# A change to a kernel

A Trainium2 kernel in raw Bass. Each change is traced through the code before it is run; then its result is given, and at the end why.

## The kernel

This version passes the check below. Parts that the changes do not touch are left out, as marked.

~~~python
from contextlib import ExitStack
import concourse.bass as bass
from concourse import mybir
ALU = mybir.AluOpType
ACT = mybir.ActivationFunctionType
F32 = mybir.dt.float32
BF16 = mybir.dt.bfloat16
FP8 = mybir.dt.float8e4
U8 = mybir.dt.uint8
P = 128
N = 1024
F = 128
NT = N // P
HALF = 512
BLK = 5
PAT = 1 << BLK
NBLK = -(-P // BLK)
PADDED = NBLK * BLK
PARTS = 3
CODE = PARTS * PAT
NO_EDGE = -1.0e10
D1 = 64
PAIRS = P // 2
QUADS = 4
GROUPS = PAIRS // QUADS
RSLOTS = 4
NO_ATT = -1.0e22
EPS = 1e-5
def wait_apart(eng, sem, value, ready):
    eng.wait_ge(sem, value)
    eng.sem_inc(ready, 1)
EXP_AT, PROBS_AT, ATTEND_AT = 6, 10, 13
TABLES_AT = (16, 20)
ROW_MAX_AT = 4
SCORES_FROM = 6
TABLE_AT = 4
def hidden_place(t, c):
    return (2 * (t * QUADS + c) + 1) * NBLK // (2 * PAIRS)
def score_place(t, h):
    return max(SCORES_FROM + t, hidden_place(t, QUADS - 1) + 3 + h)
SCORES = [(t, h) for t in range(GROUPS) for h in range(2)]
# ... lines 42 to 53 left out
PRE = 3
UNITS = NBLK + 3
ALONE = PRE + UNITS * NT + 2
RING = (UNITS + 1) * NT + 2
LOOKS = NBLK * NT
BESIDE = LOOKS + NT
SPLIT = [(0, 16), (16, NBLK)]
TILE_GROUPS = NT * GROUPS
SLOTS = 3
LAG = 2
HOTS = 4
AFTER_TABLES = NBLK - 1 - TABLES_AT[1] + 1
# ... lines 66 to 114 left out
    slot = (start + at) % SLOTS
# ... lines 116 to 146 left out
def graph_layers_0_1(nc, B, x, adj, w1, w2, a_col, code_w, pat_bias, at_d, x2_d):
    with ExitStack() as ctx:
        def sb(name, shape, dt=F32):
            return ctx.enter_context(nc.sbuf_tensor(name, shape, dt))
        def sem(name):
            return ctx.enter_context(nc.semaphore(name))
        def psum(name):
            return ctx.enter_context(nc.psum_tensor(name, [P, N], F32))
# ... lines 155 to 170 left out
        ident = sb("ident0", [P, P])
# ... lines 172 to 176 left out
        stats = sb("stats", [P, 2, NT, 6])
        mv = sb("mv", [P, 2, NT, 2])
        rstd = sb("rstd", [P, 2, NT])
        power = sb("power", [P, NT])
# ... lines 181 to 198 left out
        adj_loaded, x_loaded, x_kept = sem("adj_loaded"), sem("x_loaded"), sem("x_kept")
# ... lines 200 to 276 left out
            def load_adj(half, b, it):
                pool.dma_start(adj_sb[:, bass.ds(half * NT + it, 1), :],
                               adj[bass.ds(b, 1), bass.ds(it * P, P), :].rearrange("o p j -> p o j")
                               ).then_inc(adj_loaded, 16)
# ... lines 281 to 292 left out
            def rsqrt(i, n):
                wait_apart(pool, norm_aggr[i], n + 1, pool_passed)
                pool.tensor_scalar(rstd[:, i, :], mv[:, i, :, 1], EPS, None, ALU.add).then_inc(norm_eps[i], 1)
                wait_apart(pool, norm_eps[i], n + 1, pool_passed)
                pool.tensor_tensor(rstd[:, i, :], rstd[:, i, :], power[:, :], ALU.pow).then_inc(norm_rstd[i], 1)
# ... lines 298 to 405 left out
            def copy_turned(b0, b1, it, known, pos):
                if known >= 2:
                    act.wait_ge(look_full, att_number(b0, b1, it - 1, known - 1) + 1)
                act.wait_ge(unit_full, before(b0, b1, it, known) + (pos + 1))
                ring = ring_of(known, b0, b1, "probs")
                act.activation(prT[:, :, :], ring[:, :].rearrange("p (t i) -> p t i", t=NT),
                               ACT.Copy).then_inc(unit_free, 1)
# ... lines 413 to 621 left out
            def measure(i, n, z):
                for t in range(NT):
                    op = dve.bn_stats(stats[:, i, t, :], z[:, t, :])
                op.then_inc(norm_stats[i], 1)
                wait_apart(dve, norm_stats[i], n + 1, dve_passed)
                for t in range(NT):
                    op = dve.bn_aggr(mv[:, i, t, :], stats[:, i, t, :])
                op.then_inc(norm_aggr[i], 1)
            def normalise(i, n, z, dst):
                dve.wait_ge(norm_rstd[i], n + 1)
                for t in range(NT):
                    op = dve.tensor_scalar(dst[:, t, :], z[:, t, :], mv[:, i, t, 0:1], rstd[:, i, t:t + 1],
                                           ALU.subtract, ALU.mult)
                return op
# ... lines 636 to 738 left out
def code_constants():
# ... lines 740 to 748 left out
    return weights.reshape(P, NBLK, CODE), np.tile(1 - bits, PARTS).reshape(CODE, 1)
def graph_layers_2_3(nc, B, adj, at_d, x2_d, W2, b2, g2, be2, W3, b3, g3, be3, out):
    L2, L3 = W2.shape[1], W3.shape[1]
    PAIRED = B // 2
    with ExitStack() as ctx:
        def sb(name, shape, dt=F32):
            return ctx.enter_context(nc.sbuf_tensor(name, shape, dt))
        def sem(name):
            return ctx.enter_context(nc.semaphore(name))
        def sems(name):
            return [sem(f"{name}{q}") for q in range(2)]
        ps_h = ctx.enter_context(nc.psum_tensor("ps_h", [P, 2, N], F32))
        ps_g = ctx.enter_context(nc.psum_tensor("ps_g", [P, 2, N], F32))
        h2 = sb("h2", [P, B, N])
        affine = sb("affine", [P, 2])
        ident = sb("ident1", [P, P])
        power = sb("power1", [P, NT])
        hT = sb("hT", [P, 2, N])
        hw = sb("hw", [P, 2, PARTS, N], BF16)
        rest = sb("rest", [P, 2, N])
        x2_in = sb("x2_in", [P, 2, N])
        w2_sb = sb("w2_all", [P, L2, F])
        w3_sb = sb("w3_all", [P, L3, F])
        b2_sb, g2_sb, be2_sb = sb("b2_sb", [P, L2]), sb("g2_sb", [P, L2]), sb("be2_sb", [P, L2])
        b3_sb, g3_sb, be3_sb = (sb(n, [P, L3, F]) for n in ("b3_sb", "g3_sb", "be3_sb"))
        params_loaded = sem("params_loaded")
        ident_zero = sem("ident_zero")
        built = sem("built")
        passed = {e: sem(f"passed_{e}") for e in ("act", "dve", "pool", "pe")}
        affine_done = sem("affine_done")
        layer_2(nc, ctx, locals())
        layer_3(nc, ctx, locals())
def layer_2(nc, outer, v):
    B, L2, PAIRED = v["B"], v["L2"], v["PAIRED"]
    ps_h, ps_g, h2, affine, ident, power = (v[n] for n in ("ps_h", "ps_g", "h2", "affine", "ident", "power"))
    hT, hw, rest, x2_in = (v[n] for n in ("hT", "hw", "rest", "x2_in"))
    w2_sb, w3_sb, b2_sb, g2_sb, be2_sb = (v[n] for n in ("w2_sb", "w3_sb", "b2_sb", "g2_sb", "be2_sb"))
    at_d, x2_d, passed = v["at_d"], v["x2_d"], v["passed"]
    params_loaded, ident_zero, built, affine_done = (v[n] for n in ("params_loaded", "ident_zero", "built", "affine_done"))
    loads = [(w2_sb, v["W2"]), (w3_sb, v["W3"]), (b2_sb, v["b2"]), (g2_sb, v["g2"]), (be2_sb, v["be2"]),
             (v["b3_sb"], v["b3"]), (v["g3_sb"], v["g3"]), (v["be3_sb"], v["be3"])]
    with ExitStack() as ctx:
        def sb(name, shape, dt=F32):
            return ctx.enter_context(nc.sbuf_tensor(name, shape, dt))
        def sem(name):
            return ctx.enter_context(nc.semaphore(name))
        at = sb("at", [P, 2, NT, N], FP8)
        stats = sb("bn_st", [P, 2 * B, 6])
        mv = sb("bn_mv", [P, 2])
        rstd = sb("bn_rstd", [P, 1])
# ... lines 799 to 803 left out
        hin_done, hw_done, high_done = sem("hin_done"), sem("hw_done"), sem("high_done")
        rest_done, mid_done, split_done = sem("rest_done"), sem("mid_done"), sem("split_done")
        sum_done, relu_done = sem("sum_done"), sem("relu_done")
# ... lines 807 to 809 left out
        def pipelined(eng, l, first, ahead, behind):
            ahead(l, first, 0)
            with eng.Fori(0, PAIRED - 1) as i:
                for q in range(2):
                    ahead(l, i * 2 + q + 1, 1 - q)
                    behind(l, i * 2 + q, q)
            ahead(l, B - 1, 1)
            behind(l, B - 2, 0)
            behind(l, B - 1, 1)
# ... lines 819 to 847 left out
        def _(pool):
            pool.memset(ident[:, :], 0.0).then_inc(ident_zero, 1)
            pool.memset(power[:, :], -0.5).then_inc(built, 1)
            pool.wait_ge(ident_zero, 1)
            pool.affine_select(out=ident[:, :], in_=ident[:, :], compare_op=ALU.not_equal, fill=1.0,
                               base=0, pattern=[[-1, P]], channel_multiplier=1).then_inc(built, 1)
            pool.wait_ge(built, 2)
            with pool.Fori(0, L2) as l:
                wait_apart(pool, bn_aggr_done, l + 1, passed["pool"])
                pool.tensor_scalar(rstd[:, :], mv[:, 1:2], EPS, None, ALU.add).then_inc(bn_eps_added, 1)
                wait_apart(pool, bn_eps_added, l + 1, passed["pool"])
                pool.tensor_tensor(rstd[:, :], rstd[:, :], power[:, 0:1], ALU.pow).then_inc(bn_rstd_done, 1)
        @block.tensor
        def _(pe):
            pe.wait_ge(built, 2)
            pe.wait_ge(params_loaded, 16 * len(loads))
            def turn_x2(b, q):
                pe.wait_ge(x2_in_loaded[q], (b - q) * 8 + 16)
                for t in range(NT):
                    mm = pe.transpose(ps_h[:, q, t * P:(t + 1) * P], x2_in[:, q, t * F:(t + 1) * F], ident[:, :])
                mm.then_inc(x2_turned, 1)
            for q in range(2):
                turn_x2(q, q)
            with pe.Fori(1, PAIRED) as i:
                for q in range(2):
                    pe.wait_ge(x2_copied, i * 2 + q - 1)
                    turn_x2(i * 2 + q, q)
            def project(l, b, q):
                pe.wait_ge(hin_done, l * B + b + 1)
                for t in range(NT):
                    mm = pe.matmul(ps_h[:, q, t * P:(t + 1) * P], hT[:, q, t * P:(t + 1) * P],
                                   w2_sb[:, bass.ds(l, 1), :].rearrange("p o f -> p (o f)"),
                                   start=True, stop=True)
                mm.then_inc(hw_done, 1)
            def neighbours(l, b, q):
                wait_apart(pe, split_done, l * B + b + 1, passed["pe"])
                wait_apart(pe, at_loaded[q], l * (8 * B) + (b - q) * 8 + 16, passed["pe"])
                for k in range(NT):
                    for part in range(PARTS):
                        for h in range(2):
                            mm = pe.matmul(ps_g[:, q, h * HALF:(h + 1) * HALF], hw[:, q, part, k * P:(k + 1) * P],
                                           at[:, q, h * NT // 2:(h + 1) * NT // 2, k * P:(k + 1) * P],
                                           start=(k, part) == (0, 0), stop=(k, part) == (NT - 1, PARTS - 1))
                mm.then_inc(sum_done, 1)
            with pe.Fori(0, L2) as l:
                pipelined(pe, l, 0, project, neighbours)
        @block.scalar
        def _(act):
            act.wait_ge(x2_copied, B)
            act.wait_ge(params_loaded, 16 * len(loads))
            def row(b):
                return h2[:, bass.ds(b, 1), :].rearrange("p o n -> p (o n)")
            def enter(l, b, q):
                act.activation(hT[:, q, :], row(b), ACT.Identity, bias=affine[:, 1:2],
                               scale=affine[:, 0:1]).then_inc(hin_done, 1)
                act.wait_ge(hw_done, l * B + b + 1)
                act.activation(hw[:, q, 0, :], ps_h[:, q, :], ACT.Copy).then_inc(high_done, 1)
            def leave(l, b, q):
                wait_apart(act, sum_done, l * B + b + 1, passed["act"])
                act.activation(row(b), ps_g[:, q, :], ACT.Relu, bias=b2_sb[:, bass.ds(l, 1)]
                               ).then_inc(relu_done, 1)
            with act.Fori(0, L2) as l:
                act.wait_ge(affine_done, l + 1)
                pipelined(act, l, 0, enter, leave)
# ... lines 912 to 923 left out
            def split(l, b, q):
                s = l * B + b + 1
                dve.wait_ge(high_done, s)
                dve.tensor_tensor(rest[:, q, :], ps_h[:, q, :], hw[:, q, 0, :], ALU.subtract).then_inc(rest_done, 1)
                dve.wait_ge(rest_done, s)
                dve.tensor_copy(hw[:, q, 1, :], rest[:, q, :]).then_inc(mid_done, 1)
                dve.wait_ge(mid_done, s)
                dve.tensor_tensor(hw[:, q, 2, :], rest[:, q, :], hw[:, q, 1, :], ALU.subtract).then_inc(split_done, 1)
            def measure(l, b, q):
                dve.wait_ge(relu_done, l * B + b + 1)
                for h in range(2):
                    op = dve.bn_stats(stats[:, bass.ds(b * 2 + h, 1), :].rearrange("p o s -> p (o s)"),
                                      h2[:, bass.ds(b, 1), h * HALF:(h + 1) * HALF].rearrange("p o n -> p (o n)"))
                op.then_inc(bn_stats_done, 1)
# ... lines 938 to 948 left out
def layer_3(nc, outer, v):
    B, L2, L3, PAIRED = v["B"], v["L2"], v["L3"], v["PAIRED"]
    ps_h, ps_g, h2, affine, ident, power = (v[n] for n in ("ps_h", "ps_g", "h2", "affine", "ident", "power"))
    hT, hw, rest, x2_in = (v[n] for n in ("hT", "hw", "rest", "x2_in"))
    w3_sb, b3_sb, g3_sb, be3_sb = (v[n] for n in ("w3_sb", "b3_sb", "g3_sb", "be3_sb"))
    adj, x2_d, out, passed = v["adj"], v["x2_d"], v["out"], v["passed"]
    built, affine_done = v["built"], v["affine_done"]
    STAGES = L3 + 2
    with ExitStack() as ctx:
        def sb(name, shape, dt=F32):
            return ctx.enter_context(nc.sbuf_tensor(name, shape, dt))
        def sem(name):
            return ctx.enter_context(nc.semaphore(name))
        def sems(name):
            return [sem(f"l3_{name}{q}") for q in range(2)]
        adj_in = [sb(f"adj_in{q}", [P, NT, N], BF16) for q in range(2)]
        x3 = sb("x3", [P, 2, N])
        h = sb("h", [P, 2, N])
        hb = sb("hb", [P, 2, N])
        z = sb("z3", [P, 2, N])
        res = sb("res", [P, 2, N])
        stats = sb("st3", [P, 2, NT, 6])
        mv = sb("mv3", [P, 2, NT, 2])
        rstd = sb("rstd3", [P, 2, NT])
        adj_loaded, x2_loaded = sems("adj_loaded"), sems("x2_loaded")
        y_done, y_turned = sems("y_done"), sems("y_turned")
        z_done, st_done, mv_done = sems("z_done"), sems("st_done"), sems("mv_done")
        eps_done, rstd_done, norm_done = sems("eps_done"), sems("rstd_done"), sems("norm_done")
        scaled, shifted = sems("scaled"), sems("shifted")
        h_done, h_turned, hT_done = sems("h_done"), sems("h_turned"), sems("hT_done")
        hb_done = sems("hb_done")
        hw_done, high_done = sems("hw_done"), sems("high_done")
        rest_done, mid_done, split_done = sems("rest_done"), sems("mid_done"), sems("split_done")
        sum_done, out_stored = sems("sum_done"), sems("out_stored")
        block = ctx.enter_context(nc.Block())
        def by_node(t):
            return t.rearrange("p (t f) -> p t f", t=NT)
        @block.sync
        def _(sp):
            def load_x2(b, q):
                sp.dma_start(x2_in[:, q, :], x2_d[bass.ds(b, 1), :, :].rearrange("o p n -> p (o n)")
                             ).then_inc(x2_loaded[q], 16)
            for q in range(2):
                load_x2(q, q)
            def pair(i, last):
                if not last:
                    for q in range(2):
                        sp.wait_ge(z_done[q], i * STAGES + 1)
                        load_x2(i * 2 + 2 + q, q)
                for q in range(2):
                    sp.wait_ge(norm_done[q], i * STAGES + STAGES)
                    sp.dma_start(out[bass.ds(i * 2 + q, 1), :, :].rearrange("o (t p) f -> p (o t) f", p=P),
                                 by_node(res[:, q, :])).then_inc(out_stored[q], 16)
            with sp.Fori(0, PAIRED - 1) as i:
                pair(i, False)
            pair(PAIRED - 1, True)
            for q in range(2):
                sp.wait_ge(out_stored[q], 16 * PAIRED)
        @block.gpsimd
        def _(pool):
            def load_adj(b, q):
                pool.dma_start(adj_in[q][:, :, :], adj[bass.ds(b, 1), :, :].rearrange("o (t p) j -> p (o t) j", p=P)
                               ).then_inc(adj_loaded[q], 16)
            def rsqrt(n, q):
                wait_apart(pool, mv_done[q], n + 1, passed["pool"])
                pool.tensor_scalar(rstd[:, q, :], mv[:, q, :, 1], EPS, None, ALU.add).then_inc(eps_done[q], 1)
                wait_apart(pool, eps_done[q], n + 1, passed["pool"])
                pool.tensor_tensor(rstd[:, q, :], rstd[:, q, :], power[:, :], ALU.pow).then_inc(rstd_done[q], 1)
            def add_bias(i, l, q):
                wait_apart(pool, h_done[q], i * (L3 + 1) + l + 1, passed["pool"])
                pool.tensor_tensor(by_node(hb[:, q, :]), by_node(h[:, q, :]),
                                   b3_sb[:, l:l + 1, :].broadcast_to([P, NT, F]), ALU.add).then_inc(hb_done[q], 1)
            for q in range(2):
                load_adj(q, q)
            def pair(i, last):
                for q in range(2):
                    rsqrt(i * STAGES, q)
                for l in range(L3):
                    add_bias(i, l, 0)
                    if l > 0:
                        rsqrt(i * STAGES + l, 1)
                    add_bias(i, l, 1)
                    rsqrt(i * STAGES + 1 + l, 0)
                rsqrt(i * STAGES + L3, 1)
                if not last:
                    for q in range(2):
                        wait_apart(pool, sum_done[q], i * L3 + L3, passed["pool"])
                        load_adj(i * 2 + 2 + q, q)
                for q in range(2):
                    rsqrt(i * STAGES + STAGES - 1, q)
            with pool.Fori(0, PAIRED - 1) as i:
                pair(i, False)
            pair(PAIRED - 1, True)
        @block.tensor
        def _(pe):
            def turn(src, q):
                for t in range(NT):
                    mm = pe.transpose(ps_h[:, q, t * P:(t + 1) * P], src[:, q, t * P:(t + 1) * P], ident[:, :])
                return mm
            def project(i, l, q):
                pe.wait_ge(h_done[q], i * (L3 + 1) + l + 1)
                turn(h, q).then_inc(h_turned[q], 1)
                pe.wait_ge(hT_done[q], i * L3 + l + 1)
                for t in range(NT):
                    mm = pe.matmul(ps_h[:, q, t * P:(t + 1) * P], hT[:, q, t * P:(t + 1) * P], w3_sb[:, l, :],
                                   start=True, stop=True)
                mm.then_inc(hw_done[q], 1)
            def neighbours(i, l, q):
                pe.wait_ge(split_done[q], i * L3 + l + 1)
                if l == 0:
                    pe.wait_ge(adj_loaded[q], i * 16 + 16)
                for j in range(NT):
                    for k in range(NT):
                        for part in range(PARTS):
                            mm = pe.matmul(ps_g[:, q, j * P:(j + 1) * P], adj_in[q][:, k, j * P:(j + 1) * P],
                                           hw[:, q, part, k * P:(k + 1) * P],
                                           start=(k, part) == (0, 0), stop=(k, part) == (NT - 1, PARTS - 1))
                mm.then_inc(sum_done[q], 1)
            with pe.Fori(0, PAIRED) as i:
                for q in range(2):
                    pe.wait_ge(y_done[q], i + 1)
                    turn(hT, q).then_inc(y_turned[q], 1)
                for l in range(L3):
                    for q in range(2):
                        project(i, l, q)
                        neighbours(i, l, q)
        @block.scalar
        def _(act):
            def enter(i, q):
                b = i * 2 + q
                act.activation(hT[:, q, :], h2[:, bass.ds(b, 1), :].rearrange("p o n -> p (o n)"), ACT.Identity,
                               bias=affine[:, 1:2], scale=affine[:, 0:1]).then_inc(y_done[q], 1)
            def keep(i, q):
                act.wait_ge(norm_done[q], i * STAGES + 1)
                act.activation(h[:, q, :], x3[:, q, :], ACT.Copy).then_inc(h_done[q], 1)
            def feed(i, l, q):
                act.wait_ge(h_turned[q], i * L3 + l + 1)
                act.activation(hT[:, q, :], ps_h[:, q, :], ACT.Copy).then_inc(hT_done[q], 1)
                act.wait_ge(hw_done[q], i * L3 + l + 1)
                act.activation(hw[:, q, 0, :], ps_h[:, q, :], ACT.Copy).then_inc(high_done[q], 1)
            def relu(i, l, q):
                act.wait_ge(shifted[q], i * L3 + l + 1)
                act.activation(h[:, q, :], z[:, q, :], ACT.Relu).then_inc(h_done[q], 1)
            with act.Fori(0, PAIRED) as i:
                for q in range(2):
                    enter(i, q)
                for q in range(2):
                    keep(i, q)
                for l in range(L3):
                    feed(i, l, 0)
                    if l > 0:
                        relu(i, l - 1, 1)
                    feed(i, l, 1)
                    relu(i, l, 0)
                relu(i, L3 - 1, 1)
        @block.vector
        def _(dve):
            def normalise(i, n, q, dst):
                s = i * STAGES + n + 1
                dve.wait_ge(z_done[q], s)
                for t in range(NT):
                    op = dve.bn_stats(stats[:, q, t, :], z[:, q, t * F:(t + 1) * F])
                op.then_inc(st_done[q], 1)
                wait_apart(dve, st_done[q], s, passed["dve"])
                for t in range(NT):
                    op = dve.bn_aggr(mv[:, q, t, :], stats[:, q, t, :])
                op.then_inc(mv_done[q], 1)
                dve.wait_ge(rstd_done[q], s)
                for t in range(NT):
                    op = dve.tensor_scalar(dst[:, q, t * F:(t + 1) * F], z[:, q, t * F:(t + 1) * F],
                                           mv[:, q, t, 0:1], rstd[:, q, t:t + 1], ALU.subtract, ALU.mult)
                op.then_inc(norm_done[q], 1)
            def enter(i, q):
                dve.wait_ge(y_turned[q], i + 1)
                dve.wait_ge(x2_loaded[q], i * 16 + 16)
                dve.tensor_tensor(z[:, q, :], ps_h[:, q, :], x2_in[:, q, :], ALU.add).then_inc(z_done[q], 1)
                normalise(i, 0, q, x3)
            def split(i, l, q):
                s = i * L3 + l + 1
                dve.wait_ge(high_done[q], s)
                dve.tensor_tensor(rest[:, q, :], ps_h[:, q, :], hw[:, q, 0, :], ALU.subtract).then_inc(rest_done[q], 1)
                dve.wait_ge(rest_done[q], s)
                dve.tensor_copy(hw[:, q, 1, :], rest[:, q, :]).then_inc(mid_done[q], 1)
                dve.wait_ge(mid_done[q], s)
                dve.tensor_tensor(hw[:, q, 2, :], rest[:, q, :], hw[:, q, 1, :], ALU.subtract
                                  ).then_inc(split_done[q], 1)
            def finish(i, l, q):
                s = i * L3 + l + 1
                dve.wait_ge(hb_done[q], s)
                dve.wait_ge(sum_done[q], s)
                dve.tensor_tensor(z[:, q, :], ps_g[:, q, :], hb[:, q, :], ALU.add).then_inc(z_done[q], 1)
                normalise(i, 1 + l, q, z)
                dve.wait_ge(norm_done[q], i * STAGES + l + 2)
                dve.tensor_tensor(by_node(z[:, q, :]), by_node(z[:, q, :]),
                                  g3_sb[:, l:l + 1, :].broadcast_to([P, NT, F]), ALU.mult).then_inc(scaled[q], 1)
                dve.wait_ge(scaled[q], s)
                dve.tensor_tensor(by_node(z[:, q, :]), by_node(z[:, q, :]),
                                  be3_sb[:, l:l + 1, :].broadcast_to([P, NT, F]), ALU.add).then_inc(shifted[q], 1)
            def leave(i, q):
                dve.wait_ge(h_done[q], i * (L3 + 1) + L3 + 1)
                dve.tensor_tensor(z[:, q, :], h[:, q, :], x3[:, q, :], ALU.add).then_inc(z_done[q], 1)
                normalise(i, STAGES - 1, q, res)
            with dve.Fori(0, PAIRED) as i:
                for q in range(2):
                    enter(i, q)
                for l in range(L3):
                    split(i, l, 0)
                    if l > 0:
                        finish(i, l - 1, 1)
                    split(i, l, 1)
                    finish(i, l, 0)
                finish(i, L3 - 1, 1)
                for q in range(2):
                    leave(i, q)
                for q in range(2):
                    dve.wait_ge(out_stored[q], i * 16 + 16)
def kernel(**inputs):
# ... lines 1166 to 1170 left out
    code, bias = code_constants()
# ... lines 1172 to 1191 left out
    args = [nc.dram_tensor(n, v.shape, mybir.dt.from_np(v.dtype), kind="ExternalInput").ap()
            for n, v in arrays.items()]
    out = nc.dram_tensor("out", arrays["x_in"].shape, F32, kind="ExternalOutput").ap()
    program(nc, *args, out)
    return run_bass_kernel_spmd(nc, [arrays], core_ids=[0]).results[0]["out"]
def program(nc, x, adj, w1, w2, a, code, bias, W2, b2, g2, be2, W3, b3, g3, be3, out):
    B = x.shape[0]
    at_d = nc.dram_tensor("adj_turned", (B * NT, P, N), U8).ap()
    x2_d = nc.dram_tensor("x2_rows", (B, P, N), F32).ap()
# ... lines 1201 to 1203 left out
~~~

## The check

Each version is built for the chip and then run in the instruction-level simulator with its race detector on. The run must end, and the outputs must be finite and agree with the reference within bounds. A version can fail by a data race, a semaphore race, a deadlock, NaN or inf, wrong values, a read of memory that it has not written, or a refusal by the build. The simulator fills memory that was never written with NaN and refuses most reads of bytes that still belong to an earlier tile.

## Change 1, to the kernel above

~~~diff
--- before.py
+++ after.py
@@ -897,9 +897,10 @@
             act.wait_ge(params_loaded, 16 * len(loads))
             def row(b):
                 return h2[:, bass.ds(b, 1), :].rearrange("p o n -> p (o n)")
-            def enter(l, b, q):
+            def enter(b, q):
                 act.activation(hT[:, q, :], row(b), ACT.Identity, bias=affine[:, 1:2],
                                scale=affine[:, 0:1]).then_inc(hin_done, 1)
+            def high(l, b, q):
                 act.wait_ge(hw_done, l * B + b + 1)
                 act.activation(hw[:, q, 0, :], ps_h[:, q, :], ACT.Copy).then_inc(high_done, 1)
             def leave(l, b, q):
@@ -908,7 +909,18 @@
                                ).then_inc(relu_done, 1)
             with act.Fori(0, L2) as l:
                 act.wait_ge(affine_done, l + 1)
-                pipelined(act, l, 0, enter, leave)
+                enter(0, 0)
+                high(l, 0, 0)
+                enter(1, 1)
+                with act.Fori(0, PAIRED - 1) as i:
+                    for q in range(2):
+                        b = i * 2 + q
+                        high(l, b + 1, 1 - q)
+                        enter(b + 2, q)
+                        leave(l, b, q)
+                high(l, B - 1, 1)
+                leave(l, B - 2, 0)
+                leave(l, B - 1, 1)
         @block.vector
         def _(dve):
             dve.wait_ge(params_loaded, 16 * len(loads))
@@ -947,221 +959,308 @@
                 dve.tensor_tensor(affine[:, 1:2], be2_sb[:, bass.ds(l, 1)], prod[:, :], ALU.subtract
                                   ).then_inc(affine_done, 1)
 def layer_3(nc, outer, v):
-    B, L2, L3, PAIRED = v["B"], v["L2"], v["L3"], v["PAIRED"]
+    B, L3 = v["B"], v["L3"]
     ps_h, ps_g, h2, affine, ident, power = (v[n] for n in ("ps_h", "ps_g", "h2", "affine", "ident", "power"))
     hT, hw, rest, x2_in = (v[n] for n in ("hT", "hw", "rest", "x2_in"))
     w3_sb, b3_sb, g3_sb, be3_sb = (v[n] for n in ("w3_sb", "b3_sb", "g3_sb", "be3_sb"))
     adj, x2_d, out, passed = v["adj"], v["x2_d"], v["out"], v["passed"]
-    built, affine_done = v["built"], v["affine_done"]
-    STAGES = L3 + 2
+    IN_FLIGHT = 4
+    ROUNDS = B // IN_FLIGHT
+    STEPS = L3 * IN_FLIGHT
+    ENTER_LAYER = min(1, L3 - 1)
+    assert B % IN_FLIGHT == 0 and L3 >= 2
     with ExitStack() as ctx:
         def sb(name, shape, dt=F32):
             return ctx.enter_context(nc.sbuf_tensor(name, shape, dt))
         def sem(name):
-            return ctx.enter_context(nc.semaphore(name))
-        def sems(name):
-            return [sem(f"l3_{name}{q}") for q in range(2)]
-        adj_in = [sb(f"adj_in{q}", [P, NT, N], BF16) for q in range(2)]
-        x3 = sb("x3", [P, 2, N])
-        h = sb("h", [P, 2, N])
-        hb = sb("hb", [P, 2, N])
-        z = sb("z3", [P, 2, N])
-        res = sb("res", [P, 2, N])
-        stats = sb("st3", [P, 2, NT, 6])
-        mv = sb("mv3", [P, 2, NT, 2])
-        rstd = sb("rstd3", [P, 2, NT])
-        adj_loaded, x2_loaded = sems("adj_loaded"), sems("x2_loaded")
-        y_done, y_turned = sems("y_done"), sems("y_turned")
-        z_done, st_done, mv_done = sems("z_done"), sems("st_done"), sems("mv_done")
-        eps_done, rstd_done, norm_done = sems("eps_done"), sems("rstd_done"), sems("norm_done")
-        scaled, shifted = sems("scaled"), sems("shifted")
-        h_done, h_turned, hT_done = sems("h_done"), sems("h_turned"), sems("hT_done")
-        hb_done = sems("hb_done")
-        hw_done, high_done = sems("hw_done"), sems("high_done")
-        rest_done, mid_done, split_done = sems("rest_done"), sems("mid_done"), sems("split_done")
-        sum_done, out_stored = sems("sum_done"), sems("out_stored")
+            return ctx.enter_context(nc.semaphore("l3_" + name))
+        adj_in = [sb(f"adj_in{q}", [P, NT, N], BF16) for q in range(IN_FLIGHT)]
+        h = sb("h", [P, IN_FLIGHT, N])
+        z = sb("z3", [P, IN_FLIGHT, N])
+        stats = sb("st3", [P, 3, NT, 6])
+        mv = sb("mv3", [P, 3, NT, 2])
+        rstd = sb("rstd3", [P, 3, NT])
+        adj_loaded = [sem(f"adj_loaded{q}") for q in range(IN_FLIGHT)]
+        x2_loaded = [sem(f"x2_loaded{q}") for q in range(2)]
+        out_stored = [sem(f"out_stored{q}") for q in range(IN_FLIGHT)]
+        y_done, y_turned, y_added, x3_done = sem("y_done"), sem("y_turned"), sem("y_added"), sem("x3_done")
+        last_h, x3_added, out_done = sem("last_h"), sem("x3_added"), sem("out_done")
+        h_done, h_turned, hT_done, hb_done = sem("h_done"), sem("h_turned"), sem("hT_done"), sem("hb_done")
+        hw_done, high_done, rest_done = sem("hw_done"), sem("high_done"), sem("rest_done")
+        mid_done, split_done = sem("mid_done"), sem("split_done")
+        sum_done, sum_read = sem("sum_done"), sem("sum_read")
+        scaled, shifted, layer_normed = sem("scaled"), sem("shifted"), sem("layer_normed")
+        IN, LAYER, OUT = range(3)
+        summed = [y_added, None, x3_added]
+        normed = [x3_done, layer_normed, out_done]
+        st_done, mv_done, eps_done, rstd_done = ([sem(f"{name}{k}") for k in range(3)]
+                                                 for name in ("st_done", "mv_done", "eps_done", "rstd_done"))
         block = ctx.enter_context(nc.Block())
         def by_node(t):
             return t.rearrange("p (t f) -> p t f", t=NT)
+        def row(b):
+            return h2[:, bass.ds(b, 1), :].rearrange("p o n -> p (o n)")
         @block.sync
         def _(sp):
             def load_x2(b, q):
-                sp.dma_start(x2_in[:, q, :], x2_d[bass.ds(b, 1), :, :].rearrange("o p n -> p (o n)")
-                             ).then_inc(x2_loaded[q], 16)
-            for q in range(2):
+                sp.dma_start(x2_in[:, q % 2, :], x2_d[bass.ds(b, 1), :, :].rearrange("o p n -> p (o n)")
+                             ).then_inc(x2_loaded[q % 2], 16)
+            for q in range(IN_FLIGHT):
+                if q >= 2:
+                    sp.wait_ge(x3_done, q - 1)
                 load_x2(q, q)
-            def pair(i, last):
-                if not last:
-                    for q in range(2):
-                        sp.wait_ge(z_done[q], i * STAGES + 1)
-                        load_x2(i * 2 + 2 + q, q)
-                for q in range(2):
-                    sp.wait_ge(norm_done[q], i * STAGES + STAGES)
-                    sp.dma_start(out[bass.ds(i * 2 + q, 1), :, :].rearrange("o (t p) f -> p (o t) f", p=P),
-                                 by_node(res[:, q, :])).then_inc(out_stored[q], 16)
-            with sp.Fori(0, PAIRED - 1) as i:
-                pair(i, False)
-            pair(PAIRED - 1, True)
-            for q in range(2):
-                sp.wait_ge(out_stored[q], 16 * PAIRED)
+            def store(i):
+                for q in range(IN_FLIGHT):
+                    sp.wait_ge(out_done, i * IN_FLIGHT + q + 1)
+                    sp.dma_start(out[bass.ds(i * IN_FLIGHT + q, 1), :, :].rearrange("o (t p) f -> p (o t) f", p=P),
+                                 by_node(z[:, q, :])).then_inc(out_stored[q], 16)
+            with sp.Fori(0, ROUNDS - 1) as i:
+                for q in range(IN_FLIGHT):
+                    sp.wait_ge(x3_done, i * IN_FLIGHT + IN_FLIGHT + q - 1)
+                    load_x2(i * IN_FLIGHT + IN_FLIGHT + q, q)
+                store(i)
+            store(ROUNDS - 1)
+            for q in range(IN_FLIGHT):
+                sp.wait_ge(out_stored[q], 16 * ROUNDS)
         @block.gpsimd
         def _(pool):
             def load_adj(b, q):
                 pool.dma_start(adj_in[q][:, :, :], adj[bass.ds(b, 1), :, :].rearrange("o (t p) j -> p (o t) j", p=P)
                                ).then_inc(adj_loaded[q], 16)
-            def rsqrt(n, q):
-                wait_apart(pool, mv_done[q], n + 1, passed["pool"])
-                pool.tensor_scalar(rstd[:, q, :], mv[:, q, :, 1], EPS, None, ALU.add).then_inc(eps_done[q], 1)
-                wait_apart(pool, eps_done[q], n + 1, passed["pool"])
-                pool.tensor_tensor(rstd[:, q, :], rstd[:, q, :], power[:, :], ALU.pow).then_inc(rstd_done[q], 1)
-            def add_bias(i, l, q):
-                wait_apart(pool, h_done[q], i * (L3 + 1) + l + 1, passed["pool"])
-                pool.tensor_tensor(by_node(hb[:, q, :]), by_node(h[:, q, :]),
-                                   b3_sb[:, l:l + 1, :].broadcast_to([P, NT, F]), ALU.add).then_inc(hb_done[q], 1)
-            for q in range(2):
+            def rsqrt(kind, n):
+                wait_apart(pool, mv_done[kind], n + 1, passed["pool"])
+                pool.tensor_scalar(rstd[:, kind, :], mv[:, kind, :, 1], EPS, None, ALU.add
+                                   ).then_inc(eps_done[kind], 1)
+                wait_apart(pool, eps_done[kind], n + 1, passed["pool"])
+                pool.tensor_tensor(rstd[:, kind, :], rstd[:, kind, :], power[:, :], ALU.pow
+                                   ).then_inc(rstd_done[kind], 1)
+            def add_bias(n, s, i):
+                l, q = s // IN_FLIGHT, s % IN_FLIGHT
+                wait_apart(pool, h_done, n + 1, passed["pool"])
+                if l == 0 and i is not None:
+                    pool.wait_ge(out_stored[q], i * 16 + 16)
+                pool.tensor_tensor(by_node(z[:, q, :]), by_node(h[:, q, :]),
+                                   b3_sb[:, l:l + 1, :].broadcast_to([P, NT, F]), ALU.add).then_inc(hb_done, 1)
+            for q in range(IN_FLIGHT):
                 load_adj(q, q)
-            def pair(i, last):
-                for q in range(2):
-                    rsqrt(i * STAGES, q)
-                for l in range(L3):
-                    add_bias(i, l, 0)
-                    if l > 0:
-                        rsqrt(i * STAGES + l, 1)
-                    add_bias(i, l, 1)
-                    rsqrt(i * STAGES + 1 + l, 0)
-                rsqrt(i * STAGES + L3, 1)
-                if not last:
-                    for q in range(2):
-                        wait_apart(pool, sum_done[q], i * L3 + L3, passed["pool"])
-                        load_adj(i * 2 + 2 + q, q)
-                for q in range(2):
-                    rsqrt(i * STAGES + STAGES - 1, q)
-            with pool.Fori(0, PAIRED - 1) as i:
-                pair(i, False)
-            pair(PAIRED - 1, True)
+            for q in range(IN_FLIGHT):
+                rsqrt(IN, q)
+            for s in range(2):
+                add_bias(s, s, None)
+            def work(i, last):
+                for s in range(STEPS):
+                    l, q = s // IN_FLIGHT, s % IN_FLIGHT
+                    if l == L3 - 1 and q > 0:
+                        rsqrt(OUT, i * IN_FLIGHT + q - 1)
+                    rsqrt(LAYER, i * STEPS + s)
+                    if l == ENTER_LAYER and not last:
+                        rsqrt(IN, i * IN_FLIGHT + IN_FLIGHT + q)
+                    if l == L3 - 1 and not last:
+                        wait_apart(pool, sum_done, i * STEPS + s + 1, passed["pool"])
+                        load_adj(i * IN_FLIGHT + IN_FLIGHT + q, q)
+                    if s + 2 < STEPS:
+                        add_bias(i * STEPS + s + 2, s + 2, None)
+                    elif not last:
+                        add_bias(i * STEPS + s + 2, s + 2 - STEPS, i)
+                rsqrt(OUT, i * IN_FLIGHT + IN_FLIGHT - 1)
+            with pool.Fori(0, ROUNDS - 1) as i:
+                work(i, False)
+            work(ROUNDS - 1, True)
         @block.tensor
         def _(pe):
-            def turn(src, q):
+            def turn_y(b, q, slot):
+                pe.wait_ge(y_done, b + 1)
                 for t in range(NT):
-                    mm = pe.transpose(ps_h[:, q, t * P:(t + 1) * P], src[:, q, t * P:(t + 1) * P], ident[:, :])
-                return mm
-            def project(i, l, q):
-                pe.wait_ge(h_done[q], i * (L3 + 1) + l + 1)
-                turn(h, q).then_inc(h_turned[q], 1)
-                pe.wait_ge(hT_done[q], i * L3 + l + 1)
+                    mm = pe.transpose(ps_g[:, slot, t * P:(t + 1) * P], hT[:, slot, t * P:(t + 1) * P], ident[:, :])
+                mm.then_inc(y_turned, 1)
+            def turn(n, s):
+                q = s % IN_FLIGHT
+                pe.wait_ge(h_done, n + 1)
                 for t in range(NT):
-                    mm = pe.matmul(ps_h[:, q, t * P:(t + 1) * P], hT[:, q, t * P:(t + 1) * P], w3_sb[:, l, :],
-                                   start=True, stop=True)
-                mm.then_inc(hw_done[q], 1)
-            def neighbours(i, l, q):
-                pe.wait_ge(split_done[q], i * L3 + l + 1)
-                if l == 0:
+                    mm = pe.transpose(ps_h[:, s % 2, t * P:(t + 1) * P], h[:, q, t * P:(t + 1) * P], ident[:, :])
+                mm.then_inc(h_turned, 1)
+            def project(n, s):
+                l = s // IN_FLIGHT
+                pe.wait_ge(hT_done, n + 1)
+                for t in range(NT):
+                    mm = pe.matmul(ps_h[:, s % 2, t * P:(t + 1) * P], hT[:, s % 2, t * P:(t + 1) * P],
+                                   w3_sb[:, l, :], start=True, stop=True)
+                mm.then_inc(hw_done, 1)
+            def neighbours(i, s, q):
+                if s < IN_FLIGHT:
                     pe.wait_ge(adj_loaded[q], i * 16 + 16)
+                pe.wait_ge(sum_read, i * STEPS + s + 1)
                 for j in range(NT):
                     for k in range(NT):
                         for part in range(PARTS):
-                            mm = pe.matmul(ps_g[:, q, j * P:(j + 1) * P], adj_in[q][:, k, j * P:(j + 1) * P],
-                                           hw[:, q, part, k * P:(k + 1) * P],
+                            mm = pe.matmul(ps_g[:, s % 2, j * P:(j + 1) * P], adj_in[q][:, k, j * P:(j + 1) * P],
+                                           hw[:, s % 2, part, k * P:(k + 1) * P],
                                            start=(k, part) == (0, 0), stop=(k, part) == (NT - 1, PARTS - 1))
-                mm.then_inc(sum_done[q], 1)
-            with pe.Fori(0, PAIRED) as i:
-                for q in range(2):
-                    pe.wait_ge(y_done[q], i + 1)
-                    turn(hT, q).then_inc(y_turned[q], 1)
-                for l in range(L3):
-                    for q in range(2):
-                        project(i, l, q)
-                        neighbours(i, l, q)
+                mm.then_inc(sum_done, 1)
+            for q in range(IN_FLIGHT):
+                if q >= 2:
+                    pe.wait_ge(y_added, q - 1)
+                turn_y(q, q, q % 2)
+            turn(0, 0)
+            project(0, 0)
+            turn(1, 1)
+            pe.wait_ge(y_added, IN_FLIGHT)
+            def work(i, last):
+                for s in range(STEPS):
+                    l, q = s // IN_FLIGHT, s % IN_FLIGHT
+                    n = i * STEPS + s
+                    if s + 1 < STEPS or not last:
+                        project(n + 1, (s + 1) % STEPS)
+                    pe.wait_ge(split_done, n + 1)
+                    if s + 2 < STEPS or not last:
+                        turn(n + 2, (s + 2) % STEPS)
+                    before = s - 1 - ENTER_LAYER * IN_FLIGHT
+                    if 0 <= before < IN_FLIGHT and not last:
+                        pe.wait_ge(y_added, i * IN_FLIGHT + IN_FLIGHT + before + 1)
+                    neighbours(i, s, q)
+                    if l == ENTER_LAYER and not last:
+                        pe.wait_ge(sum_read, n + 2)
+                        turn_y(i * IN_FLIGHT + IN_FLIGHT + q, q, (s + 1) % 2)
+            with pe.Fori(0, ROUNDS - 1) as i:
+                work(i, False)
+            work(ROUNDS - 1, True)
         @block.scalar
         def _(act):
-            def enter(i, q):
-                b = i * 2 + q
-                act.activation(hT[:, q, :], h2[:, bass.ds(b, 1), :].rearrange("p o n -> p (o n)"), ACT.Identity,
-                               bias=affine[:, 1:2], scale=affine[:, 0:1]).then_inc(y_done[q], 1)
-            def keep(i, q):
-                act.wait_ge(norm_done[q], i * STAGES + 1)
-                act.activation(h[:, q, :], x3[:, q, :], ACT.Copy).then_inc(h_done[q], 1)
-            def feed(i, l, q):
-                act.wait_ge(h_turned[q], i * L3 + l + 1)
-                act.activation(hT[:, q, :], ps_h[:, q, :], ACT.Copy).then_inc(hT_done[q], 1)
-                act.wait_ge(hw_done[q], i * L3 + l + 1)
-                act.activation(hw[:, q, 0, :], ps_h[:, q, :], ACT.Copy).then_inc(high_done[q], 1)
-            def relu(i, l, q):
-                act.wait_ge(shifted[q], i * L3 + l + 1)
-                act.activation(h[:, q, :], z[:, q, :], ACT.Relu).then_inc(h_done[q], 1)
-            with act.Fori(0, PAIRED) as i:
-                for q in range(2):
-                    enter(i, q)
-                for q in range(2):
-                    keep(i, q)
-                for l in range(L3):
-                    feed(i, l, 0)
-                    if l > 0:
-                        relu(i, l - 1, 1)
-                    feed(i, l, 1)
-                    relu(i, l, 0)
-                relu(i, L3 - 1, 1)
+            def enter(b, slot):
+                act.activation(hT[:, slot, :], row(b), ACT.Identity,
+                               bias=affine[:, 1:2], scale=affine[:, 0:1]).then_inc(y_done, 1)
+            def keep(b, q):
+                wait_apart(act, x3_done, b + 1, passed["act"])
+                act.activation(h[:, q, :], row(b), ACT.Copy).then_inc(h_done, 1)
+            def copy_turned(n, s):
+                act.wait_ge(h_turned, n + 1)
+                act.activation(hT[:, s % 2, :], ps_h[:, s % 2, :], ACT.Copy).then_inc(hT_done, 1)
+            def high(n, s):
+                act.wait_ge(hw_done, n + 1)
+                act.activation(hw[:, s % 2, 0, :], ps_h[:, s % 2, :], ACT.Copy).then_inc(high_done, 1)
+            for q in range(IN_FLIGHT):
+                if q >= 2:
+                    act.wait_ge(y_turned, q - 1)
+                enter(q, q % 2)
+            for q in range(IN_FLIGHT):
+                keep(q, q)
+            copy_turned(0, 0)
+            high(0, 0)
+            copy_turned(1, 1)
+            high(1, 1)
+            copy_turned(2, 2)
+            def work(i, last):
+                for s in range(STEPS):
+                    l, q = s // IN_FLIGHT, s % IN_FLIGHT
+                    n = i * STEPS + s
+                    if l == ENTER_LAYER and not last:
+                        enter(i * IN_FLIGHT + IN_FLIGHT + q, (s + 1) % 2)
+                    if s + 2 < STEPS or not last:
+                        high(n + 2, (s + 2) % STEPS)
+                    if l == L3 - 1 and q > 0 and not last:
+                        swap(i, q - 1)
+                    if s + 3 < STEPS or not last:
+                        copy_turned(n + 3, (s + 3) % STEPS)
+                    act.wait_ge(shifted, n + 1)
+                    act.activation(h[:, q, :], z[:, q, :], ACT.Relu).then_inc(
+                        last_h if l == L3 - 1 else h_done, 1)
+                if not last:
+                    swap(i, IN_FLIGHT - 1)
+            def swap(i, q):
+                act.wait_ge(x3_added, i * IN_FLIGHT + q + 1)
+                keep(i * IN_FLIGHT + IN_FLIGHT + q, q)
+            with act.Fori(0, ROUNDS - 1) as i:
+                work(i, False)
+            work(ROUNDS - 1, True)
         @block.vector
         def _(dve):
-            def normalise(i, n, q, dst):
-                s = i * STAGES + n + 1
-                dve.wait_ge(z_done[q], s)
+            dve.sem_inc(sum_read, 2)
+            def measure(kind, n, src):
                 for t in range(NT):
-                    op = dve.bn_stats(stats[:, q, t, :], z[:, q, t * F:(t + 1) * F])
-                op.then_inc(st_done[q], 1)
-                wait_apart(dve, st_done[q], s, passed["dve"])
+                    op = dve.bn_stats(stats[:, kind, t, :], src[:, t * F:(t + 1) * F])
+                op.then_inc(st_done[kind], 1)
+                wait_apart(dve, st_done[kind], n + 1, passed["dve"])
                 for t in range(NT):
-                    op = dve.bn_aggr(mv[:, q, t, :], stats[:, q, t, :])
-                op.then_inc(mv_done[q], 1)
-                dve.wait_ge(rstd_done[q], s)
+                    op = dve.bn_aggr(mv[:, kind, t, :], stats[:, kind, t, :])
+                op.then_inc(mv_done[kind], 1)
+            def normalise(kind, n, src, dst):
+                wait_apart(dve, rstd_done[kind], n + 1, passed["dve"])
                 for t in range(NT):
-                    op = dve.tensor_scalar(dst[:, q, t * F:(t + 1) * F], z[:, q, t * F:(t + 1) * F],
-                                           mv[:, q, t, 0:1], rstd[:, q, t:t + 1], ALU.subtract, ALU.mult)
-                op.then_inc(norm_done[q], 1)
-            def enter(i, q):
-                dve.wait_ge(y_turned[q], i + 1)
-                dve.wait_ge(x2_loaded[q], i * 16 + 16)
-                dve.tensor_tensor(z[:, q, :], ps_h[:, q, :], x2_in[:, q, :], ALU.add).then_inc(z_done[q], 1)
-                normalise(i, 0, q, x3)
-            def split(i, l, q):
-                s = i * L3 + l + 1
-                dve.wait_ge(high_done[q], s)
-                dve.tensor_tensor(rest[:, q, :], ps_h[:, q, :], hw[:, q, 0, :], ALU.subtract).then_inc(rest_done[q], 1)
-                dve.wait_ge(rest_done[q], s)
-                dve.tensor_copy(hw[:, q, 1, :], rest[:, q, :]).then_inc(mid_done[q], 1)
-                dve.wait_ge(mid_done[q], s)
-                dve.tensor_tensor(hw[:, q, 2, :], rest[:, q, :], hw[:, q, 1, :], ALU.subtract
-                                  ).then_inc(split_done[q], 1)
-            def finish(i, l, q):
-                s = i * L3 + l + 1
-                dve.wait_ge(hb_done[q], s)
-                dve.wait_ge(sum_done[q], s)
-                dve.tensor_tensor(z[:, q, :], ps_g[:, q, :], hb[:, q, :], ALU.add).then_inc(z_done[q], 1)
-                normalise(i, 1 + l, q, z)
-                dve.wait_ge(norm_done[q], i * STAGES + l + 2)
+                    op = dve.tensor_scalar(dst[:, t * F:(t + 1) * F], src[:, t * F:(t + 1) * F],
+                                           mv[:, kind, t, 0:1], rstd[:, kind, t:t + 1], ALU.subtract, ALU.mult)
+                op.then_inc(normed[kind], 1)
+            def add_y(b, q, loads, slot):
+                dve.wait_ge(x2_loaded[q % 2], loads * 16)
+                dve.wait_ge(y_turned, b + 1)
+                dve.tensor_tensor(x2_in[:, q % 2, :], ps_g[:, slot, :], x2_in[:, q % 2, :], ALU.add
+                                  ).then_inc(y_added, 1)
+            def measure_x3(b, q):
+                dve.wait_ge(y_added, b + 1)
+                measure(IN, b, x2_in[:, q % 2, :])
+            def make_x3(b, q):
+                normalise(IN, b, x2_in[:, q % 2, :], row(b))
+            def split(n, s):
+                dve.wait_ge(high_done, n + 1)
+                dve.tensor_tensor(rest[:, s % 2, :], ps_h[:, s % 2, :], hw[:, s % 2, 0, :], ALU.subtract
+                                  ).then_inc(rest_done, 1)
+                dve.wait_ge(rest_done, n + 1)
+                dve.tensor_copy(hw[:, s % 2, 1, :], rest[:, s % 2, :]).then_inc(mid_done, 1)
+                dve.wait_ge(mid_done, n + 1)
+                dve.tensor_tensor(hw[:, s % 2, 2, :], rest[:, s % 2, :], hw[:, s % 2, 1, :], ALU.subtract
+                                  ).then_inc(split_done, 1)
+            def add_sum(n, s, q):
+                dve.wait_ge(hb_done, n + 1)
+                dve.wait_ge(sum_done, n + 1)
+                dve.tensor_tensor(z[:, q, :], ps_g[:, s % 2, :], z[:, q, :], ALU.add).then_inc(sum_read, 1)
+                dve.wait_ge(sum_read, n + 3)
+                measure(LAYER, n, z[:, q, :])
+            def finish(n, l, q):
+                normalise(LAYER, n, z[:, q, :], z[:, q, :])
+                dve.wait_ge(layer_normed, n + 1)
                 dve.tensor_tensor(by_node(z[:, q, :]), by_node(z[:, q, :]),
-                                  g3_sb[:, l:l + 1, :].broadcast_to([P, NT, F]), ALU.mult).then_inc(scaled[q], 1)
-                dve.wait_ge(scaled[q], s)
+                                  g3_sb[:, l:l + 1, :].broadcast_to([P, NT, F]), ALU.mult).then_inc(scaled, 1)
+                dve.wait_ge(scaled, n + 1)
                 dve.tensor_tensor(by_node(z[:, q, :]), by_node(z[:, q, :]),
-                                  be3_sb[:, l:l + 1, :].broadcast_to([P, NT, F]), ALU.add).then_inc(shifted[q], 1)
-            def leave(i, q):
-                dve.wait_ge(h_done[q], i * (L3 + 1) + L3 + 1)
-                dve.tensor_tensor(z[:, q, :], h[:, q, :], x3[:, q, :], ALU.add).then_inc(z_done[q], 1)
-                normalise(i, STAGES - 1, q, res)
-            with dve.Fori(0, PAIRED) as i:
-                for q in range(2):
-                    enter(i, q)
-                for l in range(L3):
-                    split(i, l, 0)
-                    if l > 0:
-                        finish(i, l - 1, 1)
-                    split(i, l, 1)
-                    finish(i, l, 0)
-                finish(i, L3 - 1, 1)
-                for q in range(2):
-                    leave(i, q)
-                for q in range(2):
-                    dve.wait_ge(out_stored[q], i * 16 + 16)
+                                  be3_sb[:, l:l + 1, :].broadcast_to([P, NT, F]), ALU.add).then_inc(shifted, 1)
+            def add_x3(b, q):
+                wait_apart(dve, last_h, b + 1, passed["dve"])
+                dve.tensor_tensor(z[:, q, :], h[:, q, :], row(b), ALU.add).then_inc(x3_added, 1)
+                dve.wait_ge(x3_added, b + 1)
+                measure(OUT, b, z[:, q, :])
+            def make_result(b, q):
+                normalise(OUT, b, z[:, q, :], z[:, q, :])
+            for q in range(IN_FLIGHT):
+                add_y(q, q, q // 2 + 1, q % 2)
+                measure_x3(q, q)
+                make_x3(q, q)
+            split(0, 0)
+            split(1, 1)
+            def work(i, last):
+                for s in range(STEPS):
+                    l, q = s // IN_FLIGHT, s % IN_FLIGHT
+                    n = i * STEPS + s
+                    b = i * IN_FLIGHT + q
+                    entering = l == ENTER_LAYER and not last
+                    leaving = l == L3 - 1 and q > 0
+                    if leaving:
+                        add_x3(b - 1, q - 1)
+                    add_sum(n, s, q)
+                    if entering:
+                        add_y(b + IN_FLIGHT, q, i * 2 + 2 + q // 2 + 1, (s + 1) % 2)
+                    if s + 2 < STEPS or not last:
+                        split(n + 2, (s + 2) % STEPS)
+                    if entering:
+                        measure_x3(b + IN_FLIGHT, q)
+                    finish(n, l, q)
+                    if leaving:
+                        make_result(b - 1, q - 1)
+                    if entering:
+                        make_x3(b + IN_FLIGHT, q)
+                add_x3(i * IN_FLIGHT + IN_FLIGHT - 1, IN_FLIGHT - 1)
+                make_result(i * IN_FLIGHT + IN_FLIGHT - 1, IN_FLIGHT - 1)
+            with dve.Fori(0, ROUNDS - 1) as i:
+                work(i, False)
+            work(ROUNDS - 1, True)
 def kernel(**inputs):
     import numpy as np
     import concourse.bacc as bacc
~~~

### Trace

1. The diff in order.
 - Layer 2 ACT: `enter` is split into `enter(b, q)` and `high(l, b, q)`. `enter(b + 2, q)` is hoisted ahead of `leave(l, b, q)`. It touches `hT`, `hw`, `hin_done`, `high_done`.
 - Layer 3 setup: four graphs in flight. `adj_in` has four buffers, and `h` and `z` have four slots. `x3`, `hb` and `res` are gone, and single counters replace the pairs.
 - SP: loads of `x2_in` gated by `x3_done`, stores from `z` into `out`.
 - Pool: `rsqrt(kind, n)`, `add_bias` writing `z`, and `load_adj`.
 - PE: `turn_y` into `ps_g`, then `turn`, `project`, `neighbours`.
 - ACT: `enter`, `keep`, `copy_turned`, `high`, `swap`, relu.
 - DVE: `sem_inc(sum_read, 2)`, then `add_y`, `split`, `add_sum`, `finish`, `add_x3`, `make_result`.

2. Layer 2, `hT`. Does `enter(b + 2, q)` overwrite `hT[q]` while `project(b)` still reads it? `high(l, b, q)` waited for `hw_done` at l*B+b+1 one step before. For b = 0, `high(l, 0, 0)` precedes `enter(2, 0)`. For `enter(1, 1)` in the next layer, `high(l, B-1, 1)` came before. Ordered.

3. Layer 2, PSUM. `project(b+1)` now may start before `leave(b-1)`. It writes `ps_h[1-q]`, last read by `split(b-1)`, and PE itself waited for `split_done` in `neighbours(b-1)`. `neighbours(b)` writes `ps_g[q]`, read by `leave(b-2)`. PE waits for `split_done`, which follows `high(b)`, issued on ACT after `leave(b-2)`, and the Trainium skill describes ScalarE's queue as strict FIFO. `hw[1-q]` is rewritten by `high(b+1)` after `leave(b-1)` saw `sum_done`. All hold. The sync DMA lines of this layer are left out.

4. Space. Layer 3 now holds 65536 (`adj_in`) + 16384 (`h`) + 16384 (`z`) + 864 bytes, and `h2` takes B*4096. B, L2 and L3 are not printed, so no total can be formed.

5. Layer 3 prologue. ACT `enter` q=2 waits for `y_turned` 1, so `hT[0]` is free. PE `turn_y` q=2 waits for `y_added` 1, so `ps_g[0]` is free. The load for q=2 waits for `x3_done` 1, so `x2_in[0]` is free. `make_x3(b)` writes `row(b)` of `h2`, which `enter(b)` read before `y_turned` b+1. `copy_turned(0, 0)` waits for `h_turned` 1, behind `turn_y(2)` and `turn_y(3)` on PE.

6. Counters. `h_done` gets 4 keeps, then 4 per layer for layers 0..L3-2, and `last_h` takes the last layer. A round adds 4 + 4(L3-1) = STEPS. Step n with l ≥ 1 wants n+1, which is the relu of step n-4. `x2_loaded[0]` for b = 4 wants 48, the third load in that slot. `sum_read` starts at 2. Step 0 wants 1, step 2 wants 3 (`add_sum(0)` done), and DVE's own wait n+3 is met by its own add. The counts agree.

7. Steady `hT` and `ps_h`. At ACT step s, `enter` writes `hT[(s+1)%2]`, read by `project(n+1)`. The previous step's `high(n+1)` waited for `hw_done` n+2. `copy_turned(n+3)` reuses that slot after `h_turned` n+4, which PE raises in step s+1, behind `turn_y`. `turn(n+2)` writes `ps_h[n%2]` after `split_done` n+1. `high(n+2)` waits for `project(n+2)`, issued behind `neighbours(n)`, so `hw[n%2]` is free.

8. Steady `ps_g`. `turn_y` at s waits for `sum_read` n+2, so `add_sum(n-1)` has read that slot. The next `neighbours` must wait for `add_y`. For s = 5..8, `before` = 0..3 gives `y_added` 4i+5..4i+8. With L3 ≥ 3, s = 8 exists and all four are covered. With L3 = 2, STEPS = 8 and the fourth wait is never emitted, leaving `neighbours` at the next s = 0 over `ps_g[0]` without a wait on `add_y`. L3 is not printed, so this is conditional.

9. Deadlock. `high(n+2)` on ACT step s needs PE step s+1, which needs `copy_turned(n+2)` (ACT s-1), `split(n+1)` (DVE s-1) and `turn_y(s)`, whose `enter` precedes `high`. None needs DVE's step s finish. The Pool order OUT, LAYER, IN matches DVE's `mv_done` order. SP's loads need at most `x3_done` 4i+6, raised at step 5, before the stores that Pool needs at STEPS-2. No cycle found.

10. `z` as the output buffer. `store(i)` reads `z[:, q, :]` by DMA, and `out_stored[q]` tells when that read is over. The next writer of `z[q]` is Pool: `add_bias` writes `by_node(z[:, q, :])`. Does each first-layer `add_bias` wait for the store? The guard is `if l == 0 and i is not None`.
 - s = STEPS-2 of round 0: the `elif` passes step index 0 and `i`, so l = 0, q = 0, and `out_stored[0]` ≥ 16 is waited for.
 - s = STEPS-1 of round 0: q = 1, and `out_stored[1]` ≥ 16 is waited for.
 - s = 0 of round 1: 0 + 2 < STEPS, so the call is `add_bias(STEPS + 2, 2, None)`. Here l = 0, q = 2, `i` is None, and no wait on `out_stored[2]` is emitted.
 - s = 1 of round 1: q = 3, `i` is None, no wait on `out_stored[3]`.
 In round 0 this is harmless, since nothing was stored yet.

11. Can another wait close slot 2? Pool's preceding waits are `h_done` at STEPS+3, `mv_done` of OUT and LAYER, their `eps_done`, and `out_stored[0]` and `[1]`. `h_done` STEPS+3 comes from `swap(0, 2)`, which waits for `x3_added` and `x3_done`, both DVE increments before `make_result(2)`. `mv_done[OUT]` for q = 3 puts DVE's `make_result(2)` behind Pool, but only its write, not SP's DMA. Elsewhere `out_stored` appears only in SP's final waits, after the loops. SP's next loads wait for `x3_done`, and DVE waits for them only at step 4 of the next round, after Pool's writes. The removed code had DVE wait for `out_stored[q]` at i*16+16 each pair, and that wait is gone. The Trainium skill's DMA page says a DMA's data is known to be done only when its full completion count has arrived, so `out_stored[0]` and `[1]` do not stand in for `[2]`. The store's read of `z[2]` and Pool's write are unordered, and likewise for `z[3]`.

12. Weighing. The Pool write into `z[2]` and `z[3]` at the start of each later round has no ordering with the output DMA of the round before. It needs only ROUNDS ≥ 2, and the kernel is built around that loop. The possible `ps_g` gap exists only for L3 = 2 and is of the same kind. Elapsed compute might often let the store finish, so values may look right, but a race detector should report the unordered pair. The forecast is a data race on `z`, unless B is only 4.

Verdict before the run: it fails with a data race (chance of passing: 7 in 100).

### Result

The version failed with a data race.

~~~text
RaceCondition: Single-core race (core 0)
WRITE(z3) without proper synchronization with prior op READ(z3) that updates l3_out_stored2 to 16, but this WRITE only waited on l3_out_stored2 >= 0. The prior op is SDMA packets on HWDGE queue of SP (qSPDynamicHW) engines 0,1,2,3,4,5,6,7,8,9,10,11,12,13,14,15 (#263 on engine 0).
Prior Instruction I-16995 :  SP DMACopy out=[dt.float32@out_set:R[SP_tmp_16993][[128, 128], [16384, 8], [1, 128]], R64[SP_bcreg1_lo:SP_bcreg1_hi]] in=[dt.float32@z3_set+2048:[[4096, 128], [128, 8], [1, 128]], R64[SP_bcreg1_lo:SP_bcreg1_hi]] queue=qSPDynamicHW mode=Copy oob_is_err=True cce_op=AluOpType.bypass single_packet=False ant_dge_precooked=True  update:S[l3_out_stored2]+=16
Current Instruction I-17071 :  PL TensorTensor out=[dt.float32@z3_set+2048:[[4096, 128], [1, 1024]]] in=[dt.float32@h_set+2048:[[4096, 128], [1, 1024]], dt.float32@b3_sb_set:[[384, 128], [0, 8], [1, 128]]] op=AluOpType.add  update:S[l3_hb_done]++1
~~~

## Trying a fix

Steps 10 and 11 found it: `l3_out_stored2` guards the SP read of `z3` at +2048, yet `add_bias(STEPS + 2, 2, None)` skips its wait, hence `>= 0`. Slot 3 has the same slip. Pool must await `i * 16` there, before overwriting either slot.

~~~diff
--- before.py
+++ after.py
@@ -1035,9 +1035,9 @@
                 pool.tensor_tensor(rstd[:, kind, :], rstd[:, kind, :], power[:, :], ALU.pow
                                    ).then_inc(rstd_done[kind], 1)
-            def add_bias(n, s, i):
+            def add_bias(n, s, stored):
                 l, q = s // IN_FLIGHT, s % IN_FLIGHT
                 wait_apart(pool, h_done, n + 1, passed["pool"])
-                if l == 0 and i is not None:
-                    pool.wait_ge(out_stored[q], i * 16 + 16)
+                if l == 0 and stored is not None:
+                    pool.wait_ge(out_stored[q], stored)
                 pool.tensor_tensor(by_node(z[:, q, :]), by_node(h[:, q, :]),
                                    b3_sb[:, l:l + 1, :].broadcast_to([P, NT, F]), ALU.add).then_inc(hb_done, 1)
@@ -1060,7 +1060,7 @@
                         load_adj(i * IN_FLIGHT + IN_FLIGHT + q, q)
                     if s + 2 < STEPS:
-                        add_bias(i * STEPS + s + 2, s + 2, None)
+                        add_bias(i * STEPS + s + 2, s + 2, i * 16)
                     elif not last:
-                        add_bias(i * STEPS + s + 2, s + 2 - STEPS, i)
+                        add_bias(i * STEPS + s + 2, s + 2 - STEPS, i * 16 + 16)
                 rsqrt(OUT, i * IN_FLIGHT + IN_FLIGHT - 1)
             with pool.Fori(0, ROUNDS - 1) as i:
~~~

Slots 2 and 3 now wait for i stores and slots 0 and 1 for i + 1; round 0 waits for zero. The Pool `rsqrt(OUT, ...)` calls that those stores need come earlier, so no cycle appears. The stride 384 of `b3_sb` gives L3 = 3, which covers the `ps_g` gap of step 8. A later increment on a slot follows its new wait through `hb_done`. What remains is a fault hidden behind this one or in left-out lines. Chance of passing: 88 in 100.

The patched version passed the check.

The run confirms that the missing waits on slots 2 and 3 were the fault, and shows no second one behind it; the patched version was not run on a chip. The patch cures the ordering, adds none beyond what reuse of a slot of `z` needs, and keeps the whole change. A wait on DVE at the end of each round, as in the removed code, would also do, since Pool's `rsqrt(LAYER, ...)` at step 0 waits for DVE's next round, but it would put more than Pool's write behind the stores.

## Why change 1 failed

The rule is that a DMA's read of a buffer is known to be over at its full completion count, by the Trainium skill's DMA page, so an engine's rewrite of a slot that SP stores must be ordered after a wait that shows that store's read over, such as one on that slot's own count, made by that engine or by one that it waits for. Before the change, results sat in a separate `res`, and DVE waited for `out_stored[q]` at `i * 16 + 16`. A chip has the same unordered read and write, and a late store could send out biased `h` in place of the result (not run).

The trace in hindsight. The forecast was right. Step 10 decided it by following the `None` argument to slots 2 and 3, and step 11 ruled out the other waits. The list in step 11, "Pool's preceding waits are", is incomplete: it omits `sum_done` before `load_adj` and the `mv_done` and `eps_done` of IN, but none of these orders the store.

Step 8's doubt about L3 = 2 is settled by the message, whose row stride for `b3_sb` is L3 * 128: L3 = 3, STEPS = 12, and s = 8 emits the fourth `y_added` wait. The patched version has no such gap. Step 12's condition ROUNDS ≥ 2 is settled too, since the race needs a later round. Step 3 left layer 2's unseen sync lines open, and step 4's space total stayed open because B is not printed; the patched version built and passed, so neither hid a failure.

To carry over. When an engine's rewrite of a buffer that SP stores by DMA is guarded through an optional argument, follow that argument through every call site, for each slot at the first trips of a later round, and require that the rewrite be ordered after a wait that shows that slot's store over, such as one on its own full DMA count, on the writing engine or on one that it waits for.
